# Two-layer mixture-of-experts MLP with runtime routing and seven-product block matmuls

A Trainium2 kernel in Tile, and a series of changes to it. Each change is traced through the code, then its result is given.

The kernel runs a top-1 expert layer and then a top-2 expert layer with a shared expert over 16 batch rows. VectorE sorts the work by expert; two batches that share an expert can run as a `Pair`, whose up and down products are seven block matmuls with operand sums on VectorE and GpSimd, and the rest run as `Single`. A build-time `Line` with a clock decides the order in which instructions are emitted: `ahead` emits loads and sums some quarters early, `later` queues work for a clock value, and `steps` holds the layer 1 routing for piecewise issue. Python lists in `turns` hand out the SBUF and PSUM slots, and two nested switches pick how many extra pairs run. Layer 0 rows go through `x1d` in DRAM, and layer 1 results are accumulated into `out`.

## The inputs

The reference program's inputs, by name, type and shape:

~~~text
x: float32 [16, 256, 256]
cond_8: float32 [16, 8]
L0_cond_W_up: float32 [8, 512, 256]
L0_cond_b_up: float32 [8, 512]
L0_cond_W_gate: float32 [8, 512, 256]
L0_cond_b_gate: float32 [8, 512]
L0_cond_W_down: float32 [8, 256, 512]
L0_cond_b_down: float32 [8, 256]
L1_cond_skill_gate: float32 [8, 256, 1024]
L1_cond_skill_up: float32 [8, 256, 1024]
L1_cond_skill_down: float32 [8, 1024, 256]
L1_cond_shared_gate: float32 [256, 1024]
L1_cond_shared_up: float32 [256, 1024]
L1_cond_shared_down: float32 [1024, 256]
~~~

## The kernel

This version passes the check below.

~~~python
from contextlib import ExitStack
from functools import partial
import concourse.bass as bass
import concourse.tile as tile
from concourse import mybir
from concourse._compat import with_exitstack
F32 = mybir.dt.float32
I32 = mybir.dt.int32
AF = mybir.ActivationFunctionType
ALU = mybir.AluOpType
AX = mybir.AxisListType
FLT_MAX = 3.4028234663852886e38
B, S, D, E = 16, 256, 256, 8
H0, H1 = 512, 1024
P = 128
KD = D // P
KPS = (H0 // P // 2, H1 // P // 2)
NPR = B // 2
NA = 2 * B
NP1 = (B - 1 - E + 1) // 2
NP2 = (NA - E) // 2
NS1, NS2 = B - 1 - 2 * NP1, NA - 2 * NP2
NF = 5
NB = 3
N2 = 2 * S
QW = 2 * 4 * P
QB = QW + 4
SCALE = 1.0 / 12
SPINS = 5
STEPS = (
    ("X", "A11", "B11"),
    ("Y", "A12", "B21"),
    ("X", "S2", "T2"),
    ("Q", "S1", "nT1"),
    ("X", "nS3", "nT3"),
    ("Y", "A22", "nT4"),
    ("Q", "nS4", "B22"),
)
OPENS = (True, True, False, True, False, True, False)
A_AT = {"A11": 0, "A12": 1, "A21": 2, "A22": 3}
S_AT = {"S1": 0, "S2": 1, "nS3": 2, "nS4": 3}
C11, C21, C12, C22 = range(4)
B_AT = {"B11": 0, "B21": 1, "T2": 2, "B22": 3, "nT1": 4, "nT3": 5, "nT4": 6}
UP, SINGLE_UP = 2, 8
@with_exitstack
def kernel_body(
    ctx: ExitStack,
    tc: tile.TileContext,
    x: bass.AP,
    cond: bass.AP,
    wq0: bass.AP,
    wd0: bass.AP,
    wq1: bass.AP,
    wd1: bass.AP,
    out: bass.AP,
):
    nc = tc.nc
    SP, POOL = mybir.EngineType.SP, mybir.EngineType.Pool
    ENGINES = [SP, POOL, *(getattr(mybir.EngineType, e) for e in ("PE", "DVE", "Activation"))]
    ctx.enter_context(tc.manual_schedule())
    const = ctx.enter_context(tc.tile_pool(name="const", bufs=1))
    dram = ctx.enter_context(tc.tile_pool(name="dram", bufs=1, space=bass.MemoryType.DRAM))
    ps = ctx.enter_context(tc.tile_pool(name="ps", bufs=1, space=bass.MemoryType.PSUM))
    x1d = dram.tile([B, P, KD, S], F32, name="x1d")
    qsums = [dram.tile([P, QW], F32, name=f"qsums{j}") for j in range(KPS[1])]
    dsums = dram.tile([P, 4 * KPS[1] * P], F32, name="dsums")
    RINGS = {
        "q": (6, QB), "s": (5, QB), "d": (2, 4 * KPS[1] * P), "ds": (2, 4 * KPS[1] * P),
        "c": (2, 8 * S), "bt": (7, 7 * S), "xt": (2, 7 * S), "xs": (2, KD * S), "cp": (6, N2),
        "as": (0, N2), "dz": (5, S), "ys": (3, 4 * S), "z": (1, 4 * S), "bq": (6, 4),
    }
    BANKS = {"X": 2, "Y": 2, "Q": 2, "A": 1, "B": 1}
    rings = {
        tag: [const.tile([P, width], F32, name=f"{tag}{i}") for i in range(n)]
        for tag, (n, width) in RINGS.items()
    }
    rings |= {
        tag: [ps.tile([P, N2], F32, name=f"{tag}{i}") for i in range(n)] for tag, n in BANKS.items()
    }
    turns = {tag: list(range(len(ring))) for tag, ring in rings.items()}
    spare = const.tile([P, 4 * KPS[1] * P], F32, name="spare")
    for i, (tag, at) in enumerate((("xs", 2), ("xs", 3), ("as", 0), ("as", 1))):
        rings[tag].insert(at, spare[:, i * N2 : (i + 1) * N2])
        turns[tag].append(at)
    rings["d"].append(spare)
    HELD = ("s", "d", "bt", "ys", "cp", "dz")
    turns |= {("later", tag): [] for tag in HELD}
    def take(tag, *shape, of=None):
        i = turns[tag].pop(0)
        if tag not in HELD:
            turns[tag].append(i)
        else:
            assert (tag, of) not in turns
            turns[tag, of] = i
        t = rings[tag][i]
        n = 1
        for d in shape:
            n *= d
        t = t[:, :n]
        if len(shape) == 1:
            return t
        names = "abcd"[: len(shape)]
        return t.rearrange(
            f"p ({' '.join(names)}) -> p {' '.join(names)}", **dict(zip(names, shape))
        )
    def when_free(tag, f):
        if turns[tag] and not turns["later", tag]:
            f()
        else:
            turns["later", tag].append(f)
    def give(tag, of):
        turns[tag].append(turns.pop((tag, of)))
        if turns["later", tag]:
            turns["later", tag].pop(0)()
    def bank(tag):
        return take(tag, N2)
    lg0 = const.tile([1, 1, E], F32, name="lg0")
    nc.sync.dma_start(lg0.rearrange("p b e -> p (b e)"), cond[:, :E])
    lg = const.tile([P, B, E], F32, name="lg")
    first_x = take("xs", KD, S)
    nc.sync.dma_start(first_x, x[0])
    nc.sync.dma_start(lg.rearrange("p b e -> p (b e)"), cond.partition_broadcast(P))
    idle = take("cp", N2, of="idle")
    nc.vector.memset(idle, 1.0)
    spin = bank("Y")
    for _ in range(SPINS):
        nc.tensor.matmul(spin, lhsT=idle[:, :P], rhs=idle, start=True, stop=True)
    give("cp", "idle")
    em8 = const.tile([P, E], F32, name="em8")
    for e in range(E):
        nc.vector.memset(em8[:, e : e + 1], float(e - E))
    em8b = em8.unsqueeze(1).to_broadcast([P, B, E])
    num = const.tile([P, NA], F32, name="num")
    for i in range(NA):
        nc.gpsimd.memset(num[:, i : i + 1], float(i))
    def over_experts(t):
        return t.unsqueeze(2).to_broadcast([P, B, E])
    ats = const.tile([P, NA], F32, name="ats")
    made = {}
    steps = [[]]
    class Recorder:
        def __getattr__(self, name):
            return lambda *args: steps[-1].append(partial(getattr(nc.vector, name), *args))
        @staticmethod
        def step():
            steps.append([])
    def step(v):
        if v is not nc.vector:
            v.step()
    def as_index(v, dst, src, shift, most):
        v.tensor_scalar(dst, src, float(shift), float(most), ALU.add, ALU.min)
    def first_largest(v, t, k, at):
        n, b = t.shape[0], t.shape[1]
        m = const.tile([n, b], F32, name=f"m_{k}")
        v.tensor_reduce(m, t, AX.X, ALU.max)
        cand = const.tile([n, b, E], F32, name=f"cand_{k}")
        v.tensor_tensor(cand, t, m.unsqueeze(2).to_broadcast([n, b, E]), ALU.is_equal)
        v.tensor_tensor(
            cand, cand, em8[:n].unsqueeze(1).to_broadcast([n, b, E]), ALU.mult
        )
        v.tensor_reduce(at, cand, AX.X, ALU.min)
        return m
    sq = [take(tag, KD, 2, S, of="sq") for tag in ("z", "ys")]
    def square(i, n):
        return sq[i].rearrange("p c t s -> p (c t s)")[:, : n * n].rearrange("p (i j) -> p i j", i=n)
    def order_of_work(v, n, at, layer):
        tt, red = v.tensor_tensor, v.tensor_reduce
        a, b = square(0, n), square(1, n)
        numn = num[:, :n]
        def rows(t):
            return t.unsqueeze(2).to_broadcast([P, n, n])
        def cols(t):
            return t.unsqueeze(1).to_broadcast([P, n, n])
        def small(name, dt=F32):
            return const.tile([P, n], dt, name=f"{name}_{layer}")
        count, rank, odd, key, pos = map(small, ("count", "rank", "odd", "key", "pos"))
        ri = small("ri", I32)
        tt(b, rows(numn), cols(numn), ALU.is_gt)
        step(v)
        tt(a, rows(at), cols(at), ALU.is_equal)
        step(v)
        red(count, a, AX.X, ALU.add)
        step(v)
        tt(a, a, b, ALU.mult)
        step(v)
        red(rank, a, AX.X, ALU.add)
        step(v)
        v.tensor_copy(ri, rank)
        v.tensor_single_scalar(ri, ri, 1, ALU.bitwise_and)
        v.tensor_copy(odd, ri)
        tt(count, count, rank, ALU.subtract)
        tt(count, count, odd, ALU.add)
        v.tensor_scalar(count, count, 1.0, 4096.0, ALU.is_equal, ALU.mult)
        v.scalar_tensor_tensor(key, at, float(n), numn, ALU.mult, ALU.add)
        tt(key, key, count, ALU.add)
        tt(a, rows(key), cols(key), ALU.is_gt)
        step(v)
        red(pos, a, AX.X, ALU.add)
        step(v)
        tt(a, rows(numn), cols(pos), ALU.is_equal)
        step(v)
        def sorted_(dst, x):
            tt(b, a, x, ALU.mult)
            step(v)
            red(dst, b, AX.X, ALU.add)
            step(v)
        t = small("t")
        sorted_(t, cols(at))
        as_index(v, exs[layer], t, E, E - 1)
        made[layer, "e"] = len(steps)
        i = num[:, :B].unsqueeze(1).unsqueeze(1).to_broadcast([P, n, n // B, B])
        a4, b4 = (q.rearrange("p s (k b) -> p s k b", b=B) for q in (a, b))
        tt(b4, a4, i, ALU.mult)
        step(v)
        red(t, b, AX.X, ALU.add)
        step(v)
        as_index(v, bs[layer], t, 0, B - 1)
        made[layer, "b"] = len(steps)
        red(more, count, AX.X, ALU.add)
        step(v)
        v.tensor_scalar(more, more, -1.0 / (2 * 4096), E / 2, ALU.mult, ALU.add)
        v.tensor_scalar(more_i[layer], more, 0.0, float(MOST[layer]), ALU.max, ALU.min)
        if layer:
            sorted_(wsort, cols(wts.rearrange("p k b -> p (k b)")))
            v.tensor_scalar(nwsort, wsort, -1.0, None, ALU.mult)
    exs = [const.tile([P, n], I32, name=f"exs_{i}") for i, n in enumerate((B, NA))]
    bs = [const.tile([P, n], I32, name=f"bs_{i}") for i, n in enumerate((B, NA))]
    wsort = const.tile([P, NA], F32, name="wsort")
    nwsort = const.tile([P, NA], F32, name="nwsort")
    wts = const.tile([P, 2, B], F32, name="wts")
    more = const.tile([P, 1], F32, name="more")
    MOST = ((NS1 - 1) // 2, NS2 // 2)
    more_i = [const.tile([P, 1], I32, name=f"more_{i}") for i in range(2)]
    at1, at2 = ats[:, :B], ats[:, B:]
    def choices(v):
        tt, red = v.tensor_tensor, v.tensor_reduce
        hot = [const.tile([P, B, E], F32, name=f"hot_{k}") for k in range(2)]
        tt(hot[0], em8b, over_experts(at1), ALU.is_equal)
        step(v)
        lg2 = const.tile([P, B, E], F32, name="lg2")
        v.tensor_scalar(lg2, hot[0], -2.0, 1.0, ALU.mult, ALU.add)
        step(v)
        v.scalar_tensor_tensor(lg2, lg2, FLT_MAX, lg, ALU.mult, ALU.min)
        step(v)
        first_largest(v, lg2, 2, at2)
        step(v)
        tt(hot[1], em8b, over_experts(at2), ALU.is_equal)
        step(v)
        v.tensor_scalar(ats, ats, float(-E), -1.0, ALU.max, ALU.min)
        tot = const.tile([P, B], F32, name="tot")
        red(tot, rw, AX.X, ALU.add)
        step(v)
        v.reciprocal(tot, tot)
        tt(rw, rw, over_experts(tot), ALU.mult)
        step(v)
        for k in range(2):
            tt(hot[k], rw, hot[k], ALU.mult)
            step(v)
            red(wts[:, k, :], hot[k], AX.X, ALU.add)
            step(v)
        den = const.tile([P, B], F32, name="den")
        tt(den, wts[:, 0, :], wts[:, 1, :], ALU.add)
        v.reciprocal(den, den)
        step(v)
        wsc = const.tile([P, 2, B], F32, name="wsc")
        for k in range(2):
            tt(wts[:, k, :], wts[:, k, :], den, ALU.mult)
        v.tensor_scalar(wsc, wts, SCALE, None, ALU.mult)
        v.scalar_tensor_tensor(wts, wts, 1.0 - SCALE, wsc, ALU.mult, ALU.add)
        step(v)
        order_of_work(v, NA, ats, 1)
    at0 = const.tile([1, 1], F32, name="at0")
    idx0 = const.tile([1, 1], I32, name="idx0")
    first_largest(nc.vector, lg0, 0, at0)
    as_index(nc.vector, idx0, at0, E, E - 1)
    def held(t, i, most, engine=SP):
        return nc.values_load(
            t[0:1, i : i + 1],
            engines=[engine],
            min_val=0,
            max_val=most,
            skip_runtime_bounds_check_because="held between 0 and the largest index when it is made",
        )
    class Unit:
        def __init__(self, n, layer, at, batches_at=None):
            self.n, self.layer, self.at, self.batches_at = n, layer, at, batches_at
            self.kp = KPS[layer]
            self.q, self.s = {}, {}
            self.d_from = "s" if layer == 0 and self.width == 1 else "d"
            self.acts = []
        def expert(self):
            if self.at is None:
                return E
            if not hasattr(self, "e"):
                assert not self.layer or line.routed >= made[1, "e"]
                self.e = held(exs[self.layer], self.at, E - 1)
            return self.e
        def batch(self, t, engine=SP):
            if self.batches_at is None:
                assert not self.layer or line.routed >= made[1, "b"]
                return held(bs[self.layer], self.at + t, B - 1, engine)
            at = self.batches_at[t]
            return 0 if at == B - 1 else held(bs[0], at, B - 1, engine)
        def row(self, a, t, engine=SP):
            return a[bass.ds(self.batch(t, engine), 1)].rearrange("b p c s -> (b p) c s")
        def weight(self, t, sign=1):
            v = wsort if sign > 0 else nwsort
            return v[:, self.at + t : self.at + t + 1]
        def load_q(self, j, parts=1, behind=False):
            t = take("q", QB)
            if behind:
                nc.vector.memset(t[:1, 0:1], 0.0)
                nc.gpsimd.memset(t[:1, 1:2], 0.0)
                nc.scalar.activation(t[:1, 2:3], num[:1, :1], AF.Copy)
            w = (wq0, wq1)[self.layer]
            src = w[bass.ds(self.expert(), 1), j].rearrange("e p f -> (e p) f")
            width = src.shape[1]
            cuts = [0, QW // 2, width] if parts == 2 else [0, width]
            for lo, hi in zip(cuts, cuts[1:]):
                nc.sync.dma_start(t[:, lo:hi], src[:, lo:hi])
            self.q[j] = t[:, :QW].rearrange("p (m k h) -> p m k h", m=2, k=4)
            self.bq = getattr(self, "bq", {}) | {j: t[:, QW:]}
        def load_d(self):
            blocks = 4 * self.kp * P
            t = take(self.d_from, QB if self.d_from == "s" else 4 * KPS[1] * P, of=self)
            w = (wd0, wd1)[self.layer]
            src = w[bass.ds(self.expert(), 1)].rearrange("e p f -> (e p) f")
            nc.sync.dma_start(t[:, : src.shape[1]], src)
            self.d = t[:, :blocks].rearrange("p (k j h) -> p k j h", k=4, j=self.kp)
            if not self.layer:
                self.bd = t[:, blocks : blocks + KD]
        def load_x(self):
            src = (x, x1d)[self.layer]
            if self.width == 1:
                t = take("xs", KD, S)
            elif self.layer:
                t = take("xt", 7, S)
            else:
                t = take("bt", 7, S, of=self)
            for i in range(self.width):
                nc.sync.dma_start(t[:, 2 * i : 2 * i + 2, :], self.row(src, i))
            self.xt = t
        def done(self, ys):
            line.results.append((self.layer, lambda: self.send(ys)))
            if self is shared[-2]:
                line.send()
        def send(self, ys):
            for t in range(self.width):
                b = self.batch(t, POOL if self.layer else SP)
                def row(a):
                    return a[bass.ds(b, 1)].rearrange("b p c s -> (b p) c s")
                if self.layer:
                    nc.gpsimd.dma_start(row(out), ys[:, :, t, :], accum_op=ALU.add)
                else:
                    nc.sync.dma_start(row(x1d), ys[:, :, t, :])
                    nc.sync.dma_start(row(out), ys[:, :, t, :])
            if self.layer or self.width == 2:
                give("ys", self)
    class Pair(Unit):
        width, last = 2, False
        first, step = 18, None
        def sums_x(self, spread):
            self.x = {n: self.xt[:, i, :] for n, i in B_AT.items()}
            if not self.layer:
                self.x["T2"] = take("dz", S, of=(self, "T2"))
            for i, f in enumerate(self.sums_b(self.xt, self.x["T2"])):
                if spread:
                    line.later(2 + 4 * i, f)
                else:
                    f()
        @staticmethod
        def sums_b(t, t2):
            tt = nc.vector.tensor_tensor
            return (
                lambda: tt(t[:, 4:6, :], t[:, 0:3:2, :], t[:, 2:4, :], ALU.subtract),
                lambda: tt(t2, t[:, C22, :], t[:, 4, :], ALU.add),
                lambda: tt(t[:, 6, :], t[:, C21, :], t2, ALU.subtract),
            )
        @staticmethod
        def sums_a(a, s):
            tt = nc.gpsimd.tensor_tensor
            tt(s("S1"), a("A21"), a("A22"), ALU.add)
            tt(s("S2"), s("S1"), a("A11"), ALU.subtract)
            tt(s("nS3"), a("A21"), a("A11"), ALU.subtract)
            tt(s("nS4"), s("S2"), a("A12"), ALU.subtract)
        def sums_q(self, j):
            s = take("s", QB, of=(self, j))
            flat = s[:, :QW]
            s = flat.rearrange("p (m k h) -> p m k h", m=2, k=4)
            self.s[j] = s
            if self.at is None and self is not shared[0]:
                nc.sync.dma_start(flat, qsums[j])
                return
            q = self.q[j]
            self.sums_a(lambda n: q[:, :, A_AT[n], :], lambda n: s[:, :, S_AT[n], :])
            if self is shared[0]:
                nc.gpsimd.dma_start(qsums[j], flat)
            if not self.layer:
                b = take("bq", 4)
                nc.gpsimd.tensor_copy(b, self.bq[j])
                self.bq[j] = b
        def sums_d(self):
            s = take("ds", 4, KPS[1], P)
            self.ds = s[:, :, : self.kp]
            flat = s.rearrange("p k j h -> p (k j h)")
            if self.at is None and self is not shared[0]:
                nc.sync.dma_start(flat, dsums)
                return
            d, s = self.d, self.ds
            self.sums_a(lambda n: d[:, A_AT[n]], lambda n: s[:, S_AT[n]])
            if self is shared[0]:
                nc.gpsimd.dma_start(dsums, flat)
        def load_z(self):
            self.z = take("z", KD, 2, S)
            self.stores = [], []
            self.out = [self.row(out, t, e) for t, e in enumerate((SP, mybir.EngineType.Activation))]
            for t in range(2):
                nc.sync.dma_start(self.z[:, :, t, :], self.row(out, t))
        def start(self):
            self.banks, self.copies, self.c = {}, {}, {}
        def copy(self, j, n):
            t = take("cp", N2, of=(self, n, j))
            nc.scalar.activation(t, self.banks["X", j], AF.Copy)
            self.copies[n, j] = t
        def combine(self, j, block, n, tag, op):
            nc.vector.tensor_tensor(
                self.c[j][:, block].rearrange("p m s -> p (m s)"),
                self.copies[n, j], self.banks[tag, j], op,
            )
            if block != C22:
                give("cp", (self, n, j))
        def up(self, j, k):
            tag, a, b = STEPS[k]
            if k == 0:
                self.c[j] = take("c", 4, 2, S)
            if OPENS[k]:
                self.banks[tag, j] = bank(tag)
            for m in range(2):
                nc.tensor.matmul(
                    self.banks[tag, j][:, bass.ts(m, S)],
                    lhsT=self.q[j][:, m, A_AT[a], :] if a in A_AT else self.s[j][:, m, S_AT[a], :],
                    rhs=self.x[b],
                    start=OPENS[k] and m == 0,
                    stop=True,
                    skip_group_check=True,
                )
            if k == 0:
                self.copy(j, "u1")
            elif k == 1:
                self.combine(j, C11, "u1", "Y", ALU.add)
            elif k == 2:
                if not self.layer and j == self.kp - 1:
                    give("dz", (self, "T2"))
                self.copy(j, "u2")
            elif k == 4:
                self.copy(j, "u3")
                self.combine(j, C22, "u3", "Q", ALU.subtract)
            elif k == 5:
                self.combine(j, C21, "u3", "Y", ALU.add)
            elif k == 6:
                self.combine(j, C12, "u2", "Q", ALU.subtract)
                give("s", (self, j))
        def act(self, j):
            t = take("bt", 7, S, of=(self, j))
            u, v = self.c[j][:, :, 0, :], self.c[j][:, :, 1, :]
            if self.layer:
                nc.scalar.activation(u, u, AF.Gelu_apprx_tanh)
                nc.vector.tensor_tensor(t[:, 0:4, :], u, v, ALU.mult)
            else:
                b = self.bq[j]
                for half in range(2):
                    k = slice(half, 4, 2)
                    bu, bg = b[:, half : half + 1], b[:, 2 + half : 3 + half]
                    nc.scalar.activation(u[:, k], u[:, k], AF.Silu, bias=bu)
                    nc.vector.scalar_tensor_tensor(t[:, k], v[:, k], bg, u[:, k], ALU.add, ALU.mult)
            self.acts.append(t)
        def act_sums(self, j):
            t = self.acts[j]
            for f in self.sums_b(t, t[:, 2, :]):
                f()
        def down(self, k):
            tag, a, b = STEPS[k]
            if k == 0:
                self.ys = take("ys", KD, 2, S, of=self)
            if OPENS[k]:
                self.banks[tag] = bank({"X": "A", "Q": "B", "Y": "Y"}[tag])
            src = self.d[:, A_AT[a]] if a in A_AT else self.ds[:, S_AT[a]]
            d = self.banks[tag][:, :S]
            for j in range(self.kp):
                nc.tensor.matmul(
                    d,
                    lhsT=src[:, j, :],
                    rhs=self.acts[j][:, B_AT[b], :],
                    start=OPENS[k] and j == 0,
                    stop=j == self.kp - 1,
                    skip_group_check=True,
                )
            def early(block):
                c, t = block % 2, block // 2
                e = take("dz", S, of=(self, block))
                self.copies[block] = e
                src = self.banks["X"][:, :S]
                if self.last:
                    nc.vector.tensor_tensor(e, self.z[:, c, t, :], src, ALU.add)
                elif not self.layer:
                    nc.vector.scalar_tensor_tensor(
                        e, src, self.bd[:, c : c + 1], self.xt[:, block, :], ALU.add, ALU.add
                    )
                else:
                    w = 1.0 if self.at is None else self.weight(t)
                    nc.scalar.activation(e, src, AF.Copy, scale=w)
            def late(block, tag, sign):
                c, t = block % 2, block // 2
                e, src = self.copies[block], self.banks[tag][:, :S]
                dst = self.ys[:, c, t, :]
                if self.layer and self.at is not None:
                    nc.vector.scalar_tensor_tensor(
                        dst, src, self.weight(t, sign), e, ALU.mult, ALU.add
                    )
                else:
                    nc.vector.tensor_tensor(dst, e, src, ALU.add if sign > 0 else ALU.subtract)
                if self.last:
                    queue = (nc.sync, nc.scalar)[t]
                    store = queue.dma_start(self.out[t][:, c, :], dst)
                    for other in self.stores[1 - t]:
                        tc.declare_no_dep(store.ins, other.ins, reason="another batch")
                    self.stores[t].append(store)
                give("dz", (self, block))
            if k == 0:
                early(C11)
            elif k == 1:
                late(C11, "Y", 1)
            elif k == 2:
                early(C12)
            elif k == 4:
                early(C22)
                early(C21)
                late(C22, "Q", -1)
            elif k == 5:
                late(C21, "Y", 1)
            elif k == 6:
                late(C12, "Q", -1)
                give("d", self)
                for j in range(self.kp):
                    give("bt", (self, j))
                if not self.layer:
                    give("bt", self)
                if not self.last:
                    self.done(self.ys)
        def run(self, line, among):
            self.start()
            for j in range(self.kp):
                line.quarter(self, j)
                for k in range(6):
                    line.main(UP, lambda j=j, k=k: self.up(j, k))
                line.later(2 * UP, lambda j=j: self.up(j, 6))
                line.later(
                    3 * UP, lambda j=j: when_free("bt", lambda: self.act(j))
                )
                line.later(6 * UP, lambda j=j: self.act_sums(j))
                for f in among[j] if j < len(among) else ():
                    f()
            step = self.step or (6 if self.layer else 3)
            for k in range(7):
                line.later(self.first + step * k, lambda k=k: self.down(k))
    class Single(Unit):
        width, po_bank = 1, "Y"
        def up(self, j):
            other = "Q" if self.layer or j % 2 == 0 else "Y"
            pu = [bank("X"), bank(other)]
            for m, dst in enumerate(pu):
                for half in range(2):
                    for c in range(KD):
                        nc.tensor.matmul(
                            dst[:, bass.ts(half, S)],
                            lhsT=self.q[j][:, m, 2 * half + c, :],
                            rhs=self.xt[:, c, :],
                            start=(c == 0),
                            stop=(c == KD - 1),
                        )
            gel = take("cp", N2, of=(self, "gel"))
            if self.layer:
                act = take("cp", N2, of=(self, j))
                nc.scalar.activation(gel, pu[0], AF.Gelu_apprx_tanh)
                nc.vector.tensor_tensor(act, gel, pu[1], ALU.mult)
            else:
                act = take("as", N2)
                b = self.bq[j]
                for half in range(2):
                    cols = bass.ts(half, S)
                    bu, bg = b[:, half : half + 1], b[:, 2 + half : 3 + half]
                    nc.scalar.activation(gel[:, cols], pu[0][:, cols], AF.Silu, bias=bu)
                    nc.vector.scalar_tensor_tensor(
                        act[:, cols], pu[1][:, cols], bg, gel[:, cols], ALU.add, ALU.mult
                    )
            give("cp", (self, "gel"))
            self.acts.append(act)
        def down(self, j):
            if j == 0:
                self.po = bank(self.po_bank)
            for half in range(2):
                for c in range(KD):
                    nc.tensor.matmul(
                        self.po[:, bass.ts(c, S)],
                        lhsT=self.d[:, 2 * c + half, j, :],
                        rhs=self.acts[j][:, bass.ts(half, S)],
                        start=(j == 0 and half == 0 and c == 0),
                        stop=(j == self.kp - 1 and half == 1),
                        skip_group_check=True,
                    )
            if self.layer:
                give("cp", (self, j))
            if j < self.kp - 1:
                return
            if self.layer:
                give("d", self)
                ys = take("ys", KD, 1, S, of=self)
                nc.scalar.activation(
                    ys.rearrange("p c t s -> p (c t s)"), self.po, AF.Copy, scale=self.weight(0)
                )
                self.done(ys)
            else:
                give("s", self)
                for c in range(KD):
                    xv = self.xt[:, c, :]
                    nc.vector.scalar_tensor_tensor(
                        xv, self.po[:, bass.ts(c, S)], self.bd[:, c : c + 1], xv, ALU.add, ALU.add
                    )
                self.done(self.xt.unsqueeze(2))
        def piece(self, line, j, among=False):
            line.quarter(self, j)
            if among or not self.layer:
                self.up(j)
            else:
                line.main(SINGLE_UP, lambda: self.up(j))
            if self.layer:
                line.later(SINGLE_UP, lambda: self.down(j))
        def ups(self):
            for j in range(self.kp):
                self.piece(line, j)
        def downs(self):
            for j in range(self.kp):
                self.down(j)
    class First(Single):
        def expert(self):
            if not hasattr(self, "e"):
                self.e = held(idx0, 0, E - 1)
            return self.e
        def batch(self, t, engine=SP):
            return 0
    names = iter(range(1000))
    l0_first = First(next(names), 0, B - 1)
    l0_one = Single(next(names), 0, B - 2)
    l0_pairs = [Pair(next(names), 0, 2 * i) for i in range(NP1)]
    l0_more = [Pair(next(names), 0, 2 * NP1 + 2 * i) for i in range(MOST[0])]
    l0_ones = [Single(next(names), 0, 2 * NP1 + i) for i in range(NS1 - 1)]
    l0_one.po_bank = "A"
    shared = [Pair(next(names), 1, None, (2 * i, 2 * i + 1)) for i in range(NPR)]
    pairs = [Pair(next(names), 1, 2 * i) for i in range(NP2)]
    more_pairs = [Pair(next(names), 1, 2 * NP2 + 2 * i) for i in range(MOST[1])]
    ones = [Single(next(names), 1, 2 * NP2 + i) for i in range(NS2)]
    shared[-1].last = True
    shared[-2].step = 7
    units = [l0_pairs[: NP1 - 2], [*pairs, *shared[NF : NPR - NB]]]
    tails = [l0_pairs[NP1 - 2 :], shared[-NB : 1 - NB]]
    among = {
        u: [[] for _ in range(u.kp)] for u in [*l0_pairs, *l0_more, *pairs, *more_pairs, *shared]
    }
    among[l0_pairs[0]][0].append(l0_one.downs)
    everything = [l0_first, l0_one, *l0_ones, *ones, *among]
    def in_order(units):
        order = []
        for u in units:
            for j in range(u.kp):
                order.append((u, j))
                for p in among[u][j] if u.width == 2 else ():
                    one = p.func.__self__ if isinstance(p, partial) else p.__self__
                    if isinstance(p, partial):
                        order.append((one, p.args[1]))
                    elif p == one.ups:
                        order += [(one, i) for i in range(one.kp)]
        return order
    quarters = [(u, j) for u in (l0_first, l0_one) for j in range(u.kp)]
    quarters += in_order(units[0] + tails[0])
    Q_AHEAD, S_AHEAD = 5, 3
    class Line:
        def __init__(self):
            self.clock, self.waiting, self.at, self.results = 0, [], -1, []
            self.routed = 0
        def main(self, time, f):
            f()
            self.clock += time
            self.flush(self.clock)
        def later(self, after, f):
            self.waiting.append((self.clock + after, len(self.waiting), f))
        def flush(self, until):
            while True:
                due = [w for w in self.waiting if w[0] <= until]
                if not due:
                    return
                first = min(due, key=lambda w: w[0])
                self.waiting.remove(first)
                first[2]()
        def ahead(self, i):
            at = dict(enumerate(quarters))
            if i + Q_AHEAD in at:
                u, j = at[i + Q_AHEAD]
                u.load_q(j)
            if i + S_AHEAD in at:
                u, j = at[i + S_AHEAD]
                if u.width == 2:
                    when_free("s", lambda u=u, j=j: u.sums_q(j))
                if j == 0:
                    if u.width == 2 and not u.layer:
                        when_free("bt", u.load_x)
                    else:
                        if u.layer:
                            self.send(0)
                        u.load_x()
            if i + 1 in at:
                u, j = at[i + 1]
                if u.width == 2 and j == 0:
                    u.sums_x(i > 1 and at[i][0].width == 2)
            if i < 0:
                return
            u, j = at[i]
            pair0 = u.width == 2 and not u.layer
            if j == pair0 and u is not l0_first:
                when_free(u.d_from, u.load_d)
            if pair0 and j:
                self.later(12, u.sums_d)
            elif u.width == 2 and j == 2:
                u.sums_d()
            if u is shared[-1] and j == 2:
                u.load_z()
        def quarter(self, unit, j):
            self.at += 1
            assert quarters[self.at] == (unit, j)
            self.ahead(self.at)
            self.send()
            for layer in range(2):
                u = units[layer][-1]
                if (unit, j) == (u, u.kp - 2):
                    self.announce(layer)
            for _ in range(self.routes(unit, j)):
                self.route()
        def announce(self, layer):
            n = MOST[layer] + 1
            self.arm = nc.values_load(
                more_i[layer][0:1, 0:1],
                min_val=0,
                max_val=n - 1,
                skip_runtime_bounds_check_because="held between 0 and the largest",
            )
            self.hint = tc.switch_hint(dict.fromkeys(ENGINES, self.arm), n)
        def routes(self, unit, j):
            if not unit.layer:
                return {2: 5, 3: 2}.get(self.at, 0)
            return int(j < 3)
        def route(self):
            if self.routed < len(steps):
                for f in steps[self.routed]:
                    f()
                self.routed += 1
        def send(self, upto=1):
            for layer, f in self.results:
                if layer <= upto:
                    f()
            self.results = [(layer, f) for layer, f in self.results if layer > upto]
    line = Line()
    l0_first.xt = first_x
    for j in range(l0_first.kp):
        l0_first.load_q(j, 2)
    l0_first.load_d()
    m1 = first_largest(nc.vector, lg, 1, at1)
    rw = const.tile([P, B, E], F32, name="rw")
    nc.vector.tensor_tensor(rw, lg, over_experts(m1), ALU.subtract)
    nc.scalar.activation(rw, rw, AF.Exp)
    sort1 = const.tile([P, B], F32, name="sort1")
    nc.vector.tensor_scalar(sort1, at1, float(-E), -1.0, ALU.max, ALU.min)
    nc.vector.memset(sort1[:, 0:1], 0.0)
    order_of_work(nc.vector, B, sort1, 0)
    choices(Recorder())
    steps.append([partial(give, "ys", "sq")])
    for j in range(2):
        l0_one.load_q(j)
    l0_one.load_x()
    l0_pairs[0].load_q(0)
    line.at = 0
    l0_first.up(0)
    line.ahead(0)
    for _ in range(6):
        line.route()
    line.at = 1
    l0_first.up(1)
    line.ahead(1)
    l0_first.downs()
    l0_one.ups()
    def run(units):
        for u in units:
            if u.width == 2:
                u.run(line, among[u])
            else:
                for j in range(u.kp):
                    u.piece(line, j)
    def copied(d):
        return {k: v.copy() if isinstance(v, (list, dict)) else v for k, v in d.items()}
    def arms(layer):
        objects = [turns, *(vars(u) for u in (line, *everything))]
        entry = [copied(o) for o in objects]
        order = quarters.copy()
        for k in tc.Switch(line.arm, MOST[layer] + 1, hint=line.hint):
            for o, d in zip(objects, entry):
                o.clear()
                o.update(copied(d))
            quarters[:] = order
            yield k
    def follow(units, behind=True):
        known, start = len(quarters), line.at + 1
        quarters[start:] = in_order(units)
        if known == start + Q_AHEAD - 1:
            u, j = quarters[known]
            u.load_q(j, behind=behind)
    run(units[0])
    for k in arms(0):
        mid, further = [*tails[0]], l0_more[:k]
        for i, u in enumerate(shared[:NF]):
            mid.append(u)
            if i < len(further):
                mid.append(further[i])
                u.step = 4
        places = [a for u in mid for a in among[u]]
        for a in places:
            a.clear()
        pieces = [p for u in l0_ones[2 * k :] for p in (u.ups, u.downs)]
        for a, p in zip(places[3:], pieces):
            a.append(p)
        follow([*mid, *units[1], *tails[1]], behind=False)
        run([*mid, *units[1]])
        while line.routed < len(steps):
            line.route()
        for k in arms(1):
            left = ones[2 * k :]
            rest = [*tails[1], *left[:-1], *more_pairs[:k], *shared[1 - NB :]]
            turns["xs"], turns["d"] = [0, 1], [*turns["d"], 2]
            for u in rest:
                among[u] = [[] for _ in range(u.kp)]
            if left:
                host = rest[len(left)]
                for j in range(host.kp):
                    among[host][j].append(partial(left[-1].piece, line, j, among=True))
                left[-1].po_bank, left[0].po_bank = "A", "B"
                shared[-NB].first = 24
            follow(rest)
            run(rest)
            line.flush(1 << 30)
            line.send()
def kernel(**inputs):
    import numpy as np
    import concourse.bacc as bacc
    from concourse.bass_utils import run_bass_kernel_spmd
    a = {k: np.asarray(v) for k, v in inputs.items()}
    def with_shared(w, s):
        return np.concatenate([a[w], a[s][None]], axis=0)
    def quarters(ws, kp):
        w = np.stack(ws)
        w = w.reshape(2, -1, KD, P, 2, kp, P).transpose(1, 5, 3, 0, 4, 2, 6)
        return w.reshape(-1, kp, P, QW)
    def downs(w, kp):
        w = w.reshape(-1, 2, kp, P, KD, P).transpose(0, 3, 4, 1, 2, 5)
        return w.reshape(-1, P, 4 * kp * P)
    bq = np.stack([a["L0_cond_b_up"], a["L0_cond_b_gate"]]).reshape(2, E, 2, KPS[0], P)
    bq = bq.transpose(1, 3, 4, 0, 2).reshape(E, KPS[0], P, 4)
    up0, gate0, down0 = (np.swapaxes(a[f"L0_cond_W_{n}"], 1, 2) for n in ("up", "gate", "down"))
    bd = a["L0_cond_b_down"].reshape(E, KD, P).transpose(0, 2, 1)
    wq1 = quarters(
        [
            with_shared("L1_cond_skill_gate", "L1_cond_shared_gate"),
            with_shared("L1_cond_skill_up", "L1_cond_shared_up"),
        ],
        KPS[1],
    )
    wd1 = with_shared("L1_cond_skill_down", "L1_cond_shared_down")
    x = a["x"].reshape(B, S, KD, P).transpose(0, 3, 2, 1)
    arrays = {
        "x_dram": x,
        "cond_dram": a["cond_8"].reshape(1, B * E),
        "wq0_dram": np.concatenate([quarters([up0, gate0], KPS[0]), bq], axis=-1),
        "wd0_dram": np.concatenate([downs(down0, KPS[0]), bd], axis=-1),
        "wq1_dram": wq1,
        "wd1_dram": downs(wd1, KPS[1]),
    }
    arrays = {k: np.ascontiguousarray(v) for k, v in arrays.items()}
    nc = bacc.Bacc("TRN2", target_bir_lowering=False, num_devices=1)
    args = [
        nc.dram_tensor(k, v.shape, mybir.dt.from_np(v.dtype), kind="ExternalInput").ap()
        for k, v in arrays.items()
    ]
    args.append(nc.dram_tensor("out_dram", (B, P, KD, S), F32, kind="ExternalOutput").ap())
    with tile.TileContext(nc) as tc:
        kernel_body(tc, *args)
    r = run_bass_kernel_spmd(nc, [arrays], core_ids=[0])
    y = r.results[0]["out_dram"]
    return np.ascontiguousarray(y.transpose(0, 3, 2, 1)).reshape(B, S, D)
~~~

## The check

Each version is built for the chip and then run in the instruction-level simulator with its race detector on. The run must end, and the outputs must be finite and agree with the reference within bounds. A version can fail by a data race (a PSUM bank conflict among them), a semaphore race, a deadlock, NaN or inf, wrong values, a read of memory that it has not written, or a refusal by the build. The simulator fills memory that was never written with NaN and refuses most reads of bytes that still belong to an earlier tile. Tile gives a tile its slot at its first write; tiles of one tag take their slots in the order in which the code first writes them, while other ready work may be reordered; a deadlock over slots is found when the kernel is built.

## Change 1, to the kernel above

~~~diff
--- before.py
+++ after.py
@@ -62,8 +62,6 @@
     dram = ctx.enter_context(tc.tile_pool(name="dram", bufs=1, space=bass.MemoryType.DRAM))
     ps = ctx.enter_context(tc.tile_pool(name="ps", bufs=1, space=bass.MemoryType.PSUM))
     x1d = dram.tile([B, P, KD, S], F32, name="x1d")
-    qsums = [dram.tile([P, QW], F32, name=f"qsums{j}") for j in range(KPS[1])]
-    dsums = dram.tile([P, 4 * KPS[1] * P], F32, name="dsums")
     RINGS = {
         "q": (6, QB), "s": (5, QB), "d": (2, 4 * KPS[1] * P), "ds": (2, 4 * KPS[1] * P),
         "c": (2, 8 * S), "bt": (7, 7 * S), "xt": (2, 7 * S), "xs": (2, KD * S), "cp": (6, N2),
@@ -292,7 +290,6 @@
             if self.at is None:
                 return E
             if not hasattr(self, "e"):
-                assert not self.layer or line.routed >= made[1, "e"]
                 self.e = held(exs[self.layer], self.at, E - 1)
             return self.e
         def batch(self, t, engine=SP):
@@ -359,23 +356,17 @@
     class Pair(Unit):
         width, last = 2, False
         first, step = 18, None
-        def sums_x(self, spread):
+        def sums_x(self):
             self.x = {n: self.xt[:, i, :] for n, i in B_AT.items()}
             if not self.layer:
                 self.x["T2"] = take("dz", S, of=(self, "T2"))
-            for i, f in enumerate(self.sums_b(self.xt, self.x["T2"])):
-                if spread:
-                    line.later(2 + 4 * i, f)
-                else:
-                    f()
+            self.sums_b(self.xt, self.x["T2"])
         @staticmethod
         def sums_b(t, t2):
             tt = nc.vector.tensor_tensor
-            return (
-                lambda: tt(t[:, 4:6, :], t[:, 0:3:2, :], t[:, 2:4, :], ALU.subtract),
-                lambda: tt(t2, t[:, C22, :], t[:, 4, :], ALU.add),
-                lambda: tt(t[:, 6, :], t[:, C21, :], t2, ALU.subtract),
-            )
+            tt(t[:, 4:6, :], t[:, 0:3:2, :], t[:, 2:4, :], ALU.subtract)
+            tt(t2, t[:, C22, :], t[:, 4, :], ALU.add)
+            tt(t[:, 6, :], t[:, C21, :], t2, ALU.subtract)
         @staticmethod
         def sums_a(a, s):
             tt = nc.gpsimd.tensor_tensor
@@ -385,31 +376,20 @@
             tt(s("nS4"), s("S2"), a("A12"), ALU.subtract)
         def sums_q(self, j):
             s = take("s", QB, of=(self, j))
-            flat = s[:, :QW]
-            s = flat.rearrange("p (m k h) -> p m k h", m=2, k=4)
-            self.s[j] = s
-            if self.at is None and self is not shared[0]:
-                nc.sync.dma_start(flat, qsums[j])
-                return
+            s = s[:, :QW].rearrange("p (m k h) -> p m k h", m=2, k=4)
             q = self.q[j]
             self.sums_a(lambda n: q[:, :, A_AT[n], :], lambda n: s[:, :, S_AT[n], :])
-            if self is shared[0]:
-                nc.gpsimd.dma_start(qsums[j], flat)
+            self.s[j] = s
             if not self.layer:
                 b = take("bq", 4)
                 nc.gpsimd.tensor_copy(b, self.bq[j])
                 self.bq[j] = b
         def sums_d(self):
             s = take("ds", 4, KPS[1], P)
-            self.ds = s[:, :, : self.kp]
-            flat = s.rearrange("p k j h -> p (k j h)")
-            if self.at is None and self is not shared[0]:
-                nc.sync.dma_start(flat, dsums)
-                return
-            d, s = self.d, self.ds
+            s = s[:, :, : self.kp]
+            d = self.d
             self.sums_a(lambda n: d[:, A_AT[n]], lambda n: s[:, S_AT[n]])
-            if self is shared[0]:
-                nc.gpsimd.dma_start(dsums, flat)
+            self.ds = s
         def load_z(self):
             self.z = take("z", KD, 2, S)
             self.stores = [], []
@@ -476,8 +456,7 @@
             self.acts.append(t)
         def act_sums(self, j):
             t = self.acts[j]
-            for f in self.sums_b(t, t[:, 2, :]):
-                f()
+            self.sums_b(t, t[:, 2, :])
         def down(self, k):
             tag, a, b = STEPS[k]
             if k == 0:
@@ -720,7 +699,7 @@
             if i + 1 in at:
                 u, j = at[i + 1]
                 if u.width == 2 and j == 0:
-                    u.sums_x(i > 1 and at[i][0].width == 2)
+                    u.sums_x()
             if i < 0:
                 return
             u, j = at[i]
@@ -815,19 +794,18 @@
                 o.update(copied(d))
             quarters[:] = order
             yield k
-    def follow(units, behind=True):
-        known, start = len(quarters), line.at + 1
-        quarters[start:] = in_order(units)
-        if known == start + Q_AHEAD - 1:
-            u, j = quarters[known]
-            u.load_q(j, behind=behind)
+    def follow(common, units):
+        quarters[common - 4 :] = in_order(units)
+        u, j = quarters[common]
+        u.load_q(j, behind=True)
     run(units[0])
     for k in arms(0):
-        mid, further = [*tails[0]], l0_more[:k]
+        common = len(quarters)
+        mid = [*tails[0]]
         for i, u in enumerate(shared[:NF]):
             mid.append(u)
-            if i < len(further):
-                mid.append(further[i])
+            if i < k:
+                mid.append(l0_more[i])
                 u.step = 4
         places = [a for u in mid for a in among[u]]
         for a in places:
@@ -835,11 +813,12 @@
         pieces = [p for u in l0_ones[2 * k :] for p in (u.ups, u.downs)]
         for a, p in zip(places[3:], pieces):
             a.append(p)
-        follow([*mid, *units[1], *tails[1]], behind=False)
+        follow(common, [*mid, *units[1], *tails[1]])
         run([*mid, *units[1]])
         while line.routed < len(steps):
             line.route()
         for k in arms(1):
+            common = len(quarters)
             left = ones[2 * k :]
             rest = [*tails[1], *left[:-1], *more_pairs[:k], *shared[1 - NB :]]
             turns["xs"], turns["d"] = [0, 1], [*turns["d"], 2]
@@ -851,7 +830,7 @@
                     among[host][j].append(partial(left[-1].piece, line, j, among=True))
                 left[-1].po_bank, left[0].po_bank = "A", "B"
                 shared[-NB].first = 24
-            follow(rest)
+            follow(common, rest)
             run(rest)
             line.flush(1 << 30)
             line.send()
~~~

The change recomputes the shared expert's sums for every shared pair instead of rereading them from `qsums` and `dsums`, issues `sums_x` at once, and has `follow` splice `quarters` at `common - 4`. Two things are to be checked: whether `load_d` has set `self.d` before each shared pair's `sums_d` reads it, and whether `quarters[common - 4 :]` and `quarters[common]` match the quarters still unrun and unloaded.

`ahead` queues `load_d` for a layer 1 pair at `j == 0` and calls `sums_d` at `j == 2`, 24 clock units later, since a quarter is six `line.main(UP, ...)` of 2. `turns["d"]` has two slots. A pair that starts at T gives its slot in `down(6)`, at T + 48 + 18 + 36 = T + 102; the next but one starts at T + 96 and loads 6 units in. `shared[0]`, straight behind the layer 0 pairs, loads 12 in. Around an `l0_more` pair, `u.step = 4` moves the give to T + 90, and the next shared pair starts at T + 72: 18 in. In `arms(1)` slot 2 joins. Each value is below 24, so `self.d` is set.

`run(units[0])` ends at quarter 7 and `common` is 12, so the splice starts at 8, with the same four quarters of `tails[0]`. `ahead(7)` found no entry 12; `follow` loads it, and `ahead(8)` continues with 13. In `arms(1)` the list ends with four quarters of `shared[5]` and `line.at` is `common - 5`, which gives the same match. The DMA overwrites what `behind=True` writes.

Verdict: it passes the check.

Result: the version passed the check.

## Change 2, on top of change 1

~~~diff
--- before.py
+++ after.py
@@ -134,7 +134,6 @@
     def over_experts(t):
         return t.unsqueeze(2).to_broadcast([P, B, E])
     ats = const.tile([P, NA], F32, name="ats")
-    made = {}
     steps = [[]]
     class Recorder:
         def __getattr__(self, name):
@@ -186,11 +185,14 @@
         v.tensor_copy(ri, rank)
         v.tensor_single_scalar(ri, ri, 1, ALU.bitwise_and)
         v.tensor_copy(odd, ri)
+        step(v)
         tt(count, count, rank, ALU.subtract)
         tt(count, count, odd, ALU.add)
         v.tensor_scalar(count, count, 1.0, 4096.0, ALU.is_equal, ALU.mult)
+        step(v)
         v.scalar_tensor_tensor(key, at, float(n), numn, ALU.mult, ALU.add)
         tt(key, key, count, ALU.add)
+        step(v)
         tt(a, rows(key), cols(key), ALU.is_gt)
         step(v)
         red(pos, a, AX.X, ALU.add)
@@ -205,7 +207,7 @@
         t = small("t")
         sorted_(t, cols(at))
         as_index(v, exs[layer], t, E, E - 1)
-        made[layer, "e"] = len(steps)
+        step(v)
         i = num[:, :B].unsqueeze(1).unsqueeze(1).to_broadcast([P, n, n // B, B])
         a4, b4 = (q.rearrange("p s (k b) -> p s k b", b=B) for q in (a, b))
         tt(b4, a4, i, ALU.mult)
@@ -213,11 +215,12 @@
         red(t, b, AX.X, ALU.add)
         step(v)
         as_index(v, bs[layer], t, 0, B - 1)
-        made[layer, "b"] = len(steps)
+        step(v)
         red(more, count, AX.X, ALU.add)
         step(v)
         v.tensor_scalar(more, more, -1.0 / (2 * 4096), E / 2, ALU.mult, ALU.add)
         v.tensor_scalar(more_i[layer], more, 0.0, float(MOST[layer]), ALU.max, ALU.min)
+        step(v)
         if layer:
             sorted_(wsort, cols(wts.rearrange("p k b -> p (k b)")))
             v.tensor_scalar(nwsort, wsort, -1.0, None, ALU.mult)
@@ -294,7 +297,6 @@
             return self.e
         def batch(self, t, engine=SP):
             if self.batches_at is None:
-                assert not self.layer or line.routed >= made[1, "b"]
                 return held(bs[self.layer], self.at + t, B - 1, engine)
             at = self.batches_at[t]
             return 0 if at == B - 1 else held(bs[0], at, B - 1, engine)
~~~

The change splits the recorded routing work into more steps, leaves the rate at which `routes` issues them alone, and drops `made` with its assertion in `batch`. Two things are to be checked: whether the steps that write `exs[1]` and `bs[1]` are issued before `load_q` and `load_x` of `pairs[0]` read them, and whether `wsort` and `nwsort` are written before its `down` uses them.

`line.route()` runs 6 times, then 5 and 2 times at `line.at` 2 and 3: 13 steps. After that `routes` gives one for each layer 1 quarter with `j < 3`. `pairs[0].load_q(0)` is emitted `Q_AHEAD` = 5 quarters early, in `shared[3]` with `j == 3`, when four shared pairs have added 12. That makes 25: steps 0 to 24. In the recording, `choices` closes 13 steps before `order_of_work`, and 13 more `step(v)` calls now precede `as_index(v, exs[layer], t, E, E - 1)`, which lands in step 26. `held(exs[1], 0, E - 1)` is therefore emitted before any instruction that writes `exs[1]`, and it reads bytes never written. `bs[1]` is late as well: step 29, against 26 issued at `load_x`.

`wsort` is written in step 33 and `nwsort` in step 34. `pairs[0].down(0)` falls 66 units after its start, with 13 + 15 + 3 + 2 = 33 steps issued, 0 to 32; the first use of `nwsort`, 24 units on, sees 34. Both are late too, but the load of `exs[1]` comes many quarters earlier and is met first.

Verdict: it reads memory that it has not written, or goes out of bounds.

Result: the version read memory that it had not written, or went out of bounds.

~~~text
RuntimeError: Attempt to read data for sbuf tensor exs_1_179 (id: 62) accessed memory that's uninitialized
~~~

## Change 3, on top of change 1

~~~diff
--- before.py
+++ after.py
@@ -134,7 +134,6 @@
     def over_experts(t):
         return t.unsqueeze(2).to_broadcast([P, B, E])
     ats = const.tile([P, NA], F32, name="ats")
-    made = {}
     steps = [[]]
     class Recorder:
         def __getattr__(self, name):
@@ -189,8 +188,10 @@
         tt(count, count, rank, ALU.subtract)
         tt(count, count, odd, ALU.add)
         v.tensor_scalar(count, count, 1.0, 4096.0, ALU.is_equal, ALU.mult)
+        step(v)
         v.scalar_tensor_tensor(key, at, float(n), numn, ALU.mult, ALU.add)
         tt(key, key, count, ALU.add)
+        step(v)
         tt(a, rows(key), cols(key), ALU.is_gt)
         step(v)
         red(pos, a, AX.X, ALU.add)
@@ -205,7 +206,7 @@
         t = small("t")
         sorted_(t, cols(at))
         as_index(v, exs[layer], t, E, E - 1)
-        made[layer, "e"] = len(steps)
+        step(v)
         i = num[:, :B].unsqueeze(1).unsqueeze(1).to_broadcast([P, n, n // B, B])
         a4, b4 = (q.rearrange("p s (k b) -> p s k b", b=B) for q in (a, b))
         tt(b4, a4, i, ALU.mult)
@@ -213,11 +214,12 @@
         red(t, b, AX.X, ALU.add)
         step(v)
         as_index(v, bs[layer], t, 0, B - 1)
-        made[layer, "b"] = len(steps)
+        step(v)
         red(more, count, AX.X, ALU.add)
         step(v)
         v.tensor_scalar(more, more, -1.0 / (2 * 4096), E / 2, ALU.mult, ALU.add)
         v.tensor_scalar(more_i[layer], more, 0.0, float(MOST[layer]), ALU.max, ALU.min)
+        step(v)
         if layer:
             sorted_(wsort, cols(wts.rearrange("p k b -> p (k b)")))
             v.tensor_scalar(nwsort, wsort, -1.0, None, ALU.mult)
@@ -294,7 +296,6 @@
             return self.e
         def batch(self, t, engine=SP):
             if self.batches_at is None:
-                assert not self.layer or line.routed >= made[1, "b"]
                 return held(bs[self.layer], self.at + t, B - 1, engine)
             at = self.batches_at[t]
             return 0 if at == B - 1 else held(bs[0], at, B - 1, engine)
@@ -721,7 +722,7 @@
                 u = units[layer][-1]
                 if (unit, j) == (u, u.kp - 2):
                     self.announce(layer)
-            for _ in range(self.routes(unit, j)):
+            for _ in range({2: 5, 3: 2}.get(self.at, 1)):
                 self.route()
         def announce(self, layer):
             n = MOST[layer] + 1
@@ -732,10 +733,6 @@
                 skip_runtime_bounds_check_because="held between 0 and the largest",
             )
             self.hint = tc.switch_hint(dict.fromkeys(ENGINES, self.arm), n)
-        def routes(self, unit, j):
-            if not unit.layer:
-                return {2: 5, 3: 2}.get(self.at, 0)
-            return int(j < 3)
         def route(self):
             if self.routed < len(steps):
                 for f in steps[self.routed]:
~~~

The change splits the recorded routing work into more steps, issues one step in nearly every quarter of both layers, and drops `made` with its assertion in `batch`. Two things are to be checked: whether `exs[1]` and `bs[1]` are written before `expert` and `batch` of `pairs[0]` load them, and whether `wsort`, `nwsort` and `more_i[1]` are written before `down` and `announce` read them.

The recording closes five steps more than the 30 of the version it starts from: 35. The write of `exs[1]` is in step 25 and that of `bs[1]` in step 28. Thirteen steps are issued through quarter 3, and from quarter 4 on `{2: 5, 3: 2}.get(self.at, 1)` gives one per quarter, so the 22 left are all issued by the end of quarter 25. `pairs[0]` starts at quarter 44 - 2k, which is 38 in the shortest arm; its `load_q` is emitted in `ahead(33)` there and its `load_x` in `ahead(35)`. Each arm restores `line.routed` to its entry value of 17 and emits the other 18 steps itself, so both index tiles are written first in every arm.

`more_i[1]` is in step 30, `wsort` in 32 and `nwsort` in 33. `down(0)` of `pairs[0]` comes 66 clock units after the start of quarter 38, and `announce(1)` in the third quarter of `pairs[11]`; both follow quarter 25. The last step, 34, returns the `ys` slot after the final reduction over `b` in step 32, so no scratch is given away early.

Verdict: it passes the check.

Result: the version passed the check.

## Change 4, to the kernel above

~~~diff
--- before.py
+++ after.py
@@ -662,7 +662,7 @@
     shared[-1].last = True
     shared[-2].step = 7
     units = [l0_pairs[: NP1 - 2], [*pairs, *shared[NF : NPR - NB]]]
-    tails = [l0_pairs[NP1 - 2 :], shared[-NB : 1 - NB]]
+    tails = [[l0_pairs[NP1 - 2], shared[0]], shared[-NB : 1 - NB]]
     among = {
         u: [[] for _ in range(u.kp)] for u in [*l0_pairs, *l0_more, *pairs, *more_pairs, *shared]
     }
@@ -815,15 +815,15 @@
                 o.update(copied(d))
             quarters[:] = order
             yield k
-    def follow(units, behind=True):
+    def follow(units):
         known, start = len(quarters), line.at + 1
         quarters[start:] = in_order(units)
         if known == start + Q_AHEAD - 1:
             u, j = quarters[known]
-            u.load_q(j, behind=behind)
+            u.load_q(j, behind=True)
     run(units[0])
     for k in arms(0):
-        mid, further = [*tails[0]], l0_more[:k]
+        mid, further = [l0_pairs[-2]], [l0_pairs[-1], *l0_more[:k]]
         for i, u in enumerate(shared[:NF]):
             mid.append(u)
             if i < len(further):
@@ -833,9 +833,9 @@
         for a in places:
             a.clear()
         pieces = [p for u in l0_ones[2 * k :] for p in (u.ups, u.downs)]
-        for a, p in zip(places[3:], pieces):
+        for a, p in zip(places[8:], pieces):
             a.append(p)
-        follow([*mid, *units[1], *tails[1]], behind=False)
+        follow([*mid, *units[1], *tails[1]])
         run([*mid, *units[1]])
         while line.routed < len(steps):
             line.route()
~~~

The change puts `shared[0]` in place of the last layer 0 pair in `tails[0]`, interleaves that pair with the shared pairs, and starts the single pieces at `places[8:]`. Two things are to be checked: whether the `x1d` rows of `l0_pairs[0]` are stored before `shared[0].load_x` reads them, and whether those of the last unit in `further` are stored before `pairs[0].load_x` reads them.

`quarters` now holds `l0_pairs[2]` at 8 and 9 and `shared[0]` at 10 to 13. `ahead(7)`, in the second quarter of `l0_pairs[1]`, finds `shared[0]` at `7 + S_AHEAD`, calls `self.send(0)` and then `u.load_x()`. The clock is 36: layer 0 singles add nothing and each pair quarter adds 12. `l0_pairs[0]` calls `done` only in `down(6)`, queued for 24 + 18 + 18 = 60, so `line.results` does not hold its store and `send(0)` emits nothing for it. The `batches_at` of `shared[0]` is (0, 1), exactly the rows of `l0_pairs[0]`. The DMA reads `x1d` rows that no store has filled, 128 * 2 * 256 elements each, all NaN in the simulator.

With k of 3, `further` ends with `l0_more[2]`, followed by `shared[4]` and `pairs[0]`. Started at T, it reaches `down(6)` at T + 60, while `pairs[0].load_x` is emitted in the second quarter of `shared[4]`, at T + 36. Those rows are late too for a pair routed to them, but that lies inside one arm; the load for `shared[0]` precedes the switch and is met first.

Verdict: it produces NaN or inf.

Result: the version produced NaN or inf.

~~~text
NonfiniteError: x1d_65 has 65536 nan elements, 100%
~~~
